# A change to a kernel

A Trainium2 kernel in raw Bass. Each change is traced through the code before it is run; then its result is given, and at the end why.

## The inputs

From the reference program:

~~~python
kernel_name = 'mk_dlrm_tower_d1_rec_r8_7a28a4'
~~~

The reference program's inputs, by name, type and shape:

~~~text
dense_ctx: float32 [512, 16]
ids: int32 [512, 26]
tbl_0: float32 [1250, 32]
tbl_1: float32 [125000, 32]
tbl_2: float32 [125000, 32]
tbl_3: float32 [1250, 32]
tbl_4: float32 [1000, 32]
tbl_5: float32 [1000, 32]
tbl_6: float32 [12500, 32]
tbl_7: float32 [12500, 32]
tbl_8: float32 [1250, 32]
tbl_9: float32 [1250, 32]
tbl_10: float32 [1250, 32]
tbl_11: float32 [1250, 32]
tbl_12: float32 [125000, 32]
tbl_13: float32 [1000, 32]
tbl_14: float32 [125000, 32]
tbl_15: float32 [1000, 32]
tbl_16: float32 [12500, 32]
tbl_17: float32 [12500, 32]
tbl_18: float32 [1250, 32]
tbl_19: float32 [1250, 32]
tbl_20: float32 [125000, 32]
tbl_21: float32 [125000, 32]
tbl_22: float32 [1250, 32]
tbl_23: float32 [125000, 32]
tbl_24: float32 [1000, 32]
tbl_25: float32 [1000, 32]
W_top1: float32 [272, 512]
b_top1: float32 [512]
W_top2: float32 [512, 256]
b_top2: float32 [256]
W_top3: float32 [256, 1]
L0_rec_W1: float32 [128, 26, 26]
L0_rec_b1: float32 [128]
L0_rec_W2: float32 [128, 128, 26]
L0_rec_b2: float32 [128]
~~~

## The kernel

This version passes the check below.

~~~python
from contextlib import ExitStack
import concourse.bass as bass
from concourse import mybir
F32 = mybir.dt.float32
U32 = mybir.dt.uint32
ALU = mybir.AluOpType
ACT = mybir.ActivationFunctionType
def dlrm_cin_tower(nc, dense_ctx, ids, tables, w_top1, b_top1, w_top2, b_top2, w_top3, w1, b1, w2, b2, out):
    P = 128
    BATCH, FIELDS = ids.shape
    K = tables[0].shape[1]
    H1, H2 = w1.shape[0], w2.shape[0]
    DENSE = dense_ctx.shape[1]
    TOP1, TOP2 = w_top2.shape
    TILES = BATCH // P
    QUADS = P // K
    BL = P // QUADS
    C = FIELDS // 2
    ND = C // 2 + 1
    WRAP = ND - 1
    LIN = C + WRAP
    PAIRS = ND * C
    ROWS = LIN + PAIRS
    COLS = FIELDS + 1
    GROUP = 4
    GROUPS = BL // GROUP
    EXT = 2 * C - 1
    CW = 2 * ROWS + 1
    MID1 = TOP1 // P
    MID2 = TOP2 // P
    CROSS = C * C
    PER_BANK = 512 // P
    assert (P, K, H1, H2) == (128, 32, 128, 128) and FIELDS == 2 * C and C % 2 == 1 and ROWS <= P
    with ExitStack() as ctx:
        def sb(name, shape, dt=F32):
            return ctx.enter_context(nc.sbuf_tensor(name, shape, dt))
        def bank(name):
            return ctx.enter_context(nc.psum_tensor(name, [P, 512], F32))
        def sem(name):
            return ctx.enter_context(nc.semaphore(name))
        ids_sb = sb("ids_sb", [P, TILES, FIELDS], U32)
        rows_sb = sb("rows_sb", [P, TILES, FIELDS * K])
        feat = sb("feat", [P, 2, 2, ROWS, BL])
        diag = sb("diag", [P, 2, BL, QUADS, COLS])
        mom = sb("mom", [ROWS, COLS, 2, P])
        coef = sb("coef", [P, FIELDS, CW])
        coefT = sb("coefT", [ROWS, FIELDS, 2, P])
        startup = feat[:, 1].rearrange("p c r b -> p (c r b)")
        w2_nat = startup[:, 0:H1 * FIELDS].rearrange("h (m l) -> h m l", l=FIELDS)
        w2T = startup[:, H1 * FIELDS:2 * H1 * FIELDS].rearrange("m (l h) -> m l h", l=FIELDS)
        w1_sb = sb("w1_sb", [P, FIELDS, FIELDS])
        w1s = sb("w1s", [P, CW])
        cross = sb("cross", [P, 2, EXT, C])
        bsum = sb("bsum", [P, 2, ROWS])
        bsumT = sb("bsumT", [ROWS, 2, P])
        w1T = sb("w1T", [ROWS, 2, P])
        crossT = sb("crossT", [C, C, P])
        ident = sb("ident", [P, P])
        bias_in = sb("bias_in", [P, 2])
        bias_z = sb("bias_z", [P, 2])
        dense_sb = sb("dense_sb", [P, TILES, DENSE])
        denseT = sb("denseT", [32, BATCH])
        wt1 = sb("wt1", [P, 2, TOP1])
        wt1d = sb("wt1d", [DENSE + 1, TOP1])
        wt2 = sb("wt2", [P, MID1, TOP2])
        wt3 = sb("wt3", [P, MID2])
        bt2 = sb("bt2", [P, MID2])
        z_sb = sb("z_sb", [P, 2, P])
        h1_sb = sb("h1_sb", [P, MID1 * P])
        h2_sb = sb("h2_sb", [P, MID2, P])
        y_sb = sb("y_sb", [1, BATCH])
        ring = [bank(f"ring{i}") for i in range(4)]
        z_ps = bank("z_ps")
        h1_ps = bank("h1_ps")
        h2_ps = bank("h2_ps")
        y_ps = bank("y_ps")
        s_ids = sem("s_ids")
        s_w1 = sem("s_w1")
        s_w2 = sem("s_w2")
        s_dense = sem("s_dense")
        s_top = sem("s_top")
        s_rows = [sem(f"s_rows{t}") for t in range(TILES)]
        s_zero = sem("s_zero")
        s_w1s = sem("s_w1s")
        s_w2T_pe = sem("s_w2T_pe")
        s_w2T = sem("s_w2T")
        s_own_pe = sem("s_own_pe")
        s_own = sem("s_own")
        s_other_pe = sem("s_other_pe")
        s_other = sem("s_other")
        s_bsum = sem("s_bsum")
        s_ct_pe = sem("s_ct_pe")
        s_ct_act = sem("s_ct_act")
        s_ct_dve = sem("s_ct_dve")
        s_dense_pe = sem("s_dense_pe")
        s_denseT = sem("s_denseT")
        s_fieldsT = sem("s_fieldsT")
        s_wrap = sem("s_wrap")
        s_pairs = sem("s_pairs")
        s_diag = sem("s_diag")
        s_mom_pe = sem("s_mom_pe")
        s_mom = sem("s_mom")
        s_z_pe = sem("s_z_pe")
        s_z = sem("s_z")
        s_h1_pe = sem("s_h1_pe")
        s_h1 = sem("s_h1")
        s_h2_pe = sem("s_h2_pe")
        s_h2 = sem("s_h2")
        s_y_pe = sem("s_y_pe")
        s_y = sem("s_y")
        s_out = sem("s_out")
        BANKS_W2T = -(-FIELDS // PER_BANK)
        OWN_PER_BANK = 2
        OTHER_PER_BANK = 3
        own_banks = [range(f, min(f + OWN_PER_BANK, FIELDS)) for f in range(0, FIELDS, OWN_PER_BANK)]
        other_banks = [range(f, min(f + OTHER_PER_BANK, FIELDS)) for f in range(0, FIELDS, OTHER_PER_BANK)]
        turns = [(coef[:, l, c * ROWS:(c + 1) * ROWS], ROWS, coefT[:, l, c, :])
                 for l in range(FIELDS) for c in range(2)]
        turn_banks = [(turns[n:n + PER_BANK], coefT[:, n // 2:n // 2 + PER_BANK // 2].rearrange(
            "r l c h -> r (l c h)")) for n in range(0, 2 * FIELDS, PER_BANK)]
        turn_banks.append(([(w1s[:, c * ROWS:(c + 1) * ROWS], ROWS, None) for c in range(2)],
                           w1T[:, :, :].rearrange("r c h -> r (c h)")))
        turn_banks.append(([(bsum[:, c, :], ROWS, None) for c in range(2)],
                           bsumT[:, :, :].rearrange("r c h -> r (c h)")))
        for l0 in range(0, C, PER_BANK):
            l1 = min(l0 + PER_BANK, C)
            turn_banks.append(([(cross[:, 0, WRAP:WRAP + C, l], C, None) for l in range(l0, l1)],
                               crossT[:, l0:l1, :].rearrange("i l h -> i (l h)")))
        def turned(eng, upto):
            eng.wait_ge(s_ct_act, (upto + 1) // 2)
            if upto // 2 > 0:
                eng.wait_ge(s_ct_dve, upto // 2)
        block = ctx.enter_context(nc.Block())
        @block.sync
        def _(sp):
            sp.dma_start(ids_sb[:, :, :], ids.bitcast(U32).rearrange("(t p) f -> p t f", p=P)).then_inc(s_ids, 16)
            sp.dma_start(w2_nat, w2).then_inc(s_w2, 16)
            sp.dma_start(w1_sb[:, :, :], w1).then_inc(s_w1, 16)
            with nc.allow_non_contiguous_dma(reason="a few hundred biases"):
                sp.dma_start(bias_in[:, 0:1], b1.rearrange("(p a) -> p a", a=1)).then_inc(s_w1, 16)
                sp.dma_start(bias_in[:, 1:2], b2.rearrange("(p a) -> p a", a=1)).then_inc(s_w1, 16)
                sp.dma_start(dense_sb[:, :, :], dense_ctx.rearrange("(t p) f -> p t f", p=P)).then_inc(s_dense, 16)
                sp.dma_start(wt1[:, :, :], w_top1[0:2 * P, :].rearrange("(c p) n -> p c n", p=P)).then_inc(s_top, 16)
                sp.dma_start(wt1d[0:DENSE, :], w_top1[2 * P:2 * P + DENSE, :]).then_inc(s_top, 16)
                sp.dma_start(wt1d[DENSE:DENSE + 1, :], b_top1.rearrange("(a n) -> a n", a=1)).then_inc(s_top, 16)
                sp.dma_start(wt2[:, :, :], w_top2.rearrange("(c p) n -> p c n", p=P)).then_inc(s_top, 16)
                sp.dma_start(wt3[:, :], w_top3.rearrange("(c p) a -> p (c a)", p=P)).then_inc(s_top, 16)
                sp.dma_start(bt2[:, :], b_top2.rearrange("(c p) -> p c", p=P)).then_inc(s_top, 16)
            sp.wait_ge(s_y, 1)
            sp.dma_start(out.rearrange("b a -> a b"), y_sb[:, :]).then_inc(s_out, 16)
            sp.wait_ge(s_out, 16)
        @block.gpsimd
        def _(pool):
            nc.gpsimd.memset(ident[:, :], 0.0).then_inc(s_zero, 1)
            pool.wait_ge(s_zero, 1)
            nc.gpsimd.affine_select(out=ident[:, :], in_=ident[:, :], compare_op=ALU.not_equal, fill=1.0, base=0,
                                    pattern=[[-1, P]], channel_multiplier=1).then_inc(s_zero, 1)
            pool.wait_ge(s_ids, 16)
            for t in range(TILES):
                for f in range(FIELDS):
                    nc.gpsimd.indirect_dma_start(
                        rows_sb[:, t, f * K:(f + 1) * K], None, tables[f],
                        bass.IndirectOffsetOnAxis(ap=ids_sb[:, t, f:f + 1], axis=0)).then_inc(s_rows[t], 16)
        @block.scalar
        def _(act):
            def copy_diag(t):
                act.wait_ge(s_fieldsT, t + 1)
                if t == 0:
                    act.wait_ge(s_w1s, 2)
                if t >= 2:
                    act.wait_ge(s_mom_pe, 2 * GROUPS * (t - 1))
                for q in range(QUADS):
                    src = feat[q * K:(q + 1) * K, t % 2, :, 0:C, :]
                    dst = diag[q * K:(q + 1) * K, t % 2, :, q, 0:FIELDS].rearrange("p b (c i) -> p c i b", c=2)
                    nc.scalar.copy(dst, src).then_inc(s_diag, 1)
            def copy_moments(t):
                for n in range(2 * GROUPS):
                    c, g = divmod(n, GROUPS)
                    act.wait_ge(s_mom_pe, 2 * GROUPS * t + n + 1)
                    if n == 0 and t >= 1:
                        act.wait_ge(s_z_pe, t)
                    src = ring[n % 4][0:ROWS, 0:GROUP * QUADS * COLS].rearrange(
                        "r (b q l) -> r b q l", b=GROUP, q=QUADS)
                    dst = mom[:, :, c, :].rearrange("r l (q g b) -> r g b q l", q=QUADS, b=GROUP)[:, g]
                    nc.scalar.copy(dst, src).then_inc(s_mom, 1)
            def copy_z(t):
                act.wait_ge(s_z_pe, t + 1)
                if t >= 1:
                    act.wait_ge(s_h1_pe, t)
                for n in range(2):
                    nc.scalar.activation(z_sb[:, n, :], z_ps[:, n * P:(n + 1) * P], ACT.Identity,
                                         bias=bias_z[:, n:n + 1]).then_inc(s_z, 1)
            for n in range(BANKS_W2T):
                f0, f1 = n * PER_BANK, min((n + 1) * PER_BANK, FIELDS)
                act.wait_ge(s_w2T_pe, n + 1)
                nc.scalar.copy(w2T[:, f0:f1, :].rearrange("m l h -> m (l h)"),
                               ring[n % 4][:, 0:(f1 - f0) * P]).then_inc(s_w2T, 1)
            for n, fs in enumerate(own_banks):
                act.wait_ge(s_own_pe, n + 1)
                nc.scalar.copy(coef[:, fs[0]:fs[-1] + 1, :].rearrange("h l r -> h (l r)"),
                               ring[n % 4][:, 0:len(fs) * CW]).then_inc(s_own, 1)
            copy_diag(0)
            copy_moments(0)
            for n, (group, dst) in enumerate(turn_banks):
                if n % 2 == 0:
                    act.wait_ge(s_ct_pe, n + 1)
                    nc.scalar.copy(dst, ring[n % 4][0:group[0][1], 0:len(group) * P]).then_inc(s_ct_act, 1)
            for t in range(1, TILES):
                copy_diag(t)
                if t == 1:
                    act.wait_ge(s_w1s, 3)
                copy_z(t - 1)
                copy_moments(t)
            copy_z(TILES - 1)
        @block.vector
        def _(dve):
            nc.vector.memset(w1s[:, :], 0.0).then_inc(s_w1s, 1)
            nc.vector.memset(diag[:, :, :, :, :].rearrange("p u b q l -> p (u b q l)"), 0.0)
            nc.vector.memset(bsum[:, :, :], 0.0)
            nc.vector.memset(denseT[:, :], 1.0).then_inc(s_w1s, 1)
            dve.wait_ge(s_w1s, 2)
            for u in range(2):
                for q in range(QUADS):
                    last = nc.vector.memset(diag[q * K:(q + 1) * K, u, :, q, FIELDS], 1.0)
            dve.wait_ge(s_w1, 48)
            nc.vector.tensor_scalar(bias_z[:, :], bias_in[:, :], float(K), None, ALU.mult).then_inc(s_w1s, 1)
            pairs = w1s[:, 0:2 * ROWS].rearrange("m (c r) -> m c r", c=2)[:, :, LIN:ROWS].rearrange(
                "m c (d i) -> m d c i", d=ND)
            for c in range(2):
                for d in range(ND):
                    for i0, i1 in ((0, C - d), (C - d, C)):
                        if i0 == i1:
                            continue
                        j0 = (i0 + d) % C
                        n = i1 - i0
                        whole = w1_sb[:, :, :].rearrange("m i j -> m (i j)")
                        a = (c * C + i0) * FIELDS + c * C + j0
                        b = (c * C + j0) * FIELDS + c * C + i0
                        ij = whole[:, a:a + (n - 1) * (FIELDS + 1) + 1:FIELDS + 1]
                        ji = whole[:, b:b + (n - 1) * (FIELDS + 1) + 1:FIELDS + 1]
                        dst = pairs[:, d, c, i0:i1]
                        if d == 0:
                            nc.vector.tensor_copy(dst, ij)
                        else:
                            nc.vector.tensor_tensor(dst, ij, ji, ALU.add)
                x = slice(c * C, (c + 1) * C)
                y = slice((1 - c) * C, (2 - c) * C)
                nc.vector.tensor_tensor(cross[:, c, WRAP:WRAP + C, :], w1_sb[:, x, y],
                                        w1_sb[:, y, x].rearrange("m j i -> m i j"), ALU.add).then_inc(s_w1s, 1)
            nc.vector.tensor_copy(w1s[:, 2 * ROWS:CW], bias_in[:, 0:1]).then_inc(s_w1s, 1)
            dve.wait_ge(s_w1s, 5)
            for c in range(2):
                nc.vector.tensor_copy(cross[:, c, 0:WRAP, :], cross[:, c, C:C + WRAP, :])
                nc.vector.tensor_copy(cross[:, c, WRAP + C:EXT, :], cross[:, c, WRAP:2 * WRAP, :]).then_inc(s_w1s, 1)
            dve.wait_ge(s_dense_pe, 1)
            nc.vector.tensor_copy(denseT[0:DENSE, :], y_ps[0:DENSE, 0:BATCH]).then_inc(s_denseT, 1)
            def transpose_fields(t):
                dve.wait_ge(s_rows[t], 16 * FIELDS)
                if t == 1:
                    dve.wait_ge(s_other_pe, len(other_banks))
                if t >= 2:
                    dve.wait_ge(s_mom_pe, 2 * GROUPS * (t - 1))
                    dve.wait_ge(s_diag, QUADS * (t - 1))
                for c in range(2):
                    last = nc.vector.transpose(feat[:, t % 2, c, 0:C, :].rearrange("p i b -> p (i b)"),
                                               rows_sb[:, t, c * C * K:(c + 1) * C * K])
                last.then_inc(s_fieldsT, 1)
                dve.wait_ge(s_fieldsT, t + 1)
                nc.vector.tensor_copy(feat[:, t % 2, :, C:LIN, :], feat[:, t % 2, :, 0:WRAP, :]).then_inc(s_wrap, 1)
                dve.wait_ge(s_wrap, t + 1)
                for c in range(2):
                    f = feat[:, t % 2, c].rearrange("p r b -> p (r b)")
                    one = f[:, 0:C * BL].unsqueeze(1).to_broadcast([P, ND, C * BL])
                    dst = f[:, LIN * BL:ROWS * BL].rearrange("p (d ib) -> p d ib", d=ND)
                    win = f[:, 0:C * BL].unsqueeze(1)
                    two = bass.AP(win.tensor, win.offset, [list(win.ap[0]), [BL, ND], [1, C * BL]])
                    nc.vector.tensor_tensor(dst, one, two, ALU.mult).then_inc(s_pairs, 1)
            def relu1(t):
                dve.wait_ge(s_h1_pe, t + 1)
                if t >= 1:
                    dve.wait_ge(s_h2_pe, t)
                nc.vector.tensor_scalar(h1_sb[:, :], h1_ps[:, 0:MID1 * P], 0.0, None, ALU.max).then_inc(s_h1, 1)
            def relu2(t):
                dve.wait_ge(s_h2_pe, t + 1)
                if t >= 1:
                    dve.wait_ge(s_y_pe, t)
                for m in range(MID2):
                    nc.vector.tensor_scalar(h2_sb[:, m, :], h2_ps[:, m * P:(m + 1) * P], bt2[:, m:m + 1], 0.0,
                                            ALU.add, ALU.max).then_inc(s_h2, 1)
            for n, fs in enumerate(other_banks):
                dve.wait_ge(s_other_pe, n + 1)
                if n == 0:
                    dve.wait_ge(s_own, len(own_banks))
                for k, f in enumerate(fs):
                    c, a = divmod(f, C)
                    got = ring[n % 4][:, k * CROSS:(k + 1) * CROSS].rearrange("h (u l) -> h u l", u=C)
                    ls = slice((1 - c) * C, (2 - c) * C)
                    table = coef[:, ls, c * ROWS + LIN:(c + 1) * ROWS].rearrange("h l r -> h r l")
                    parts = [(table[:, a:a + C * (ND - 1) + 1:C, :], got[:, WRAP:, :])]
                    down = min(WRAP, a)
                    if down:
                        r0 = (C - 1) * 1 + a
                        parts.append((table[:, r0:r0 + (C - 1) * (down - 1) + 1:C - 1, :],
                                      got[:, WRAP - 1 - (down - 1):WRAP, :][:, ::-1, :]))
                    if down < WRAP:
                        r0 = (C - 1) * (down + 1) + C + a
                        cnt = WRAP - down
                        parts.append((table[:, r0:r0 + (C - 1) * (cnt - 1) + 1:C - 1, :],
                                      got[:, 0:cnt, :][:, ::-1, :]))
                    for dst, src in parts:
                        last = nc.vector.tensor_tensor(dst, dst, src, ALU.add)
                    last.then_inc(s_other, 1)
                    dve.wait_ge(s_other, f + 1)
            for c in range(2):
                last = nc.vector.tensor_copy(bsum[:, c, 0:C], coef[:, c * C:(c + 1) * C, 2 * ROWS])
            last.then_inc(s_bsum, 1)
            transpose_fields(0)
            for n, (group, dst) in enumerate(turn_banks):
                if n % 2 == 1:
                    dve.wait_ge(s_ct_pe, n + 1)
                    nc.vector.tensor_copy(dst, ring[n % 4][0:group[0][1], 0:len(group) * P]).then_inc(s_ct_dve, 1)
            for t in range(1, TILES):
                transpose_fields(t)
                if t == 1:
                    dve.wait_ge(s_top, 96)
                relu1(t - 1)
                relu2(t - 1)
            relu1(TILES - 1)
            relu2(TILES - 1)
            dve.wait_ge(s_y_pe, TILES)
            nc.vector.tensor_copy(y_sb[:, :], y_ps[0:1, 0:BATCH]).then_inc(s_y, 1)
        @block.tensor
        def _(pe):
            pe.wait_ge(s_zero, 2)
            pe.wait_ge(s_w2, 16)
            for n in range(BANKS_W2T):
                if n >= 4:
                    pe.wait_ge(s_w2T, n - 3)
                for k, f in enumerate(range(n * PER_BANK, min((n + 1) * PER_BANK, FIELDS))):
                    last = nc.tensor.transpose(ring[n % 4][:, k * P:(k + 1) * P], w2_nat[:, :, f], ident[:, :])
                last.then_inc(s_w2T_pe, 1)
            pe.wait_ge(s_dense, 16)
            for t in range(TILES):
                last = nc.tensor.transpose(y_ps[0:DENSE, t * P:(t + 1) * P], dense_sb[:, t, :], ident[:, :])
            last.then_inc(s_dense_pe, 1)
            pe.wait_ge(s_w2T, BANKS_W2T)
            pe.wait_ge(s_w1s, 6)
            for n, fs in enumerate(own_banks):
                if n >= 4:
                    pe.wait_ge(s_own, n - 3)
                for k, f in enumerate(fs):
                    last = nc.tensor.matmul(ring[n % 4][:, k * CW:(k + 1) * CW], w2T[:, f, :], w1s[:, :],
                                            start=True, stop=True)
                last.then_inc(s_own_pe, 1)
            pe.wait_ge(s_own, len(own_banks))
            pe.wait_ge(s_w1s, 8)
            for n, fs in enumerate(other_banks):
                if n >= 4:
                    pe.wait_ge(s_other, OTHER_PER_BANK * (n - 3))
                for k, f in enumerate(fs):
                    c, a = divmod(f, C)
                    last = nc.tensor.matmul(ring[n % 4][:, k * CROSS:(k + 1) * CROSS], w2T[:, f, :],
                                            cross[:, c, a:a + C, :].rearrange("m x l -> m (x l)"),
                                            start=True, stop=True)
                last.then_inc(s_other_pe, 1)
            pe.wait_ge(s_other, FIELDS)
            def moments(t):
                pe.wait_ge(s_diag, QUADS * (t + 1))
                for n in range(2 * GROUPS):
                    c, g = divmod(n, GROUPS)
                    pe.wait_ge(s_pairs, 2 * t + c + 1)
                    if n >= 4 or t >= 1:
                        pe.wait_ge(s_mom, 2 * GROUPS * t + n - 3)
                    for b in range(GROUP):
                        s = g * GROUP + b
                        last = nc.tensor.matmul(ring[n % 4][0:ROWS, b * QUADS * COLS:(b + 1) * QUADS * COLS],
                                                feat[:, t % 2, c, :, s],
                                                diag[:, t % 2, s].rearrange("p q l -> p (q l)"),
                                                start=True, stop=True)
                    last.then_inc(s_mom_pe, 1)
            def contract(t):
                pe.wait_ge(s_mom, 2 * GROUPS * (t + 1))
                if t >= 1:
                    pe.wait_ge(s_z, 2 * t)
                z1 = [(w1T[:, c, :], mom[:, FIELDS, c, :]) for c in range(2)]
                z1 += [(crossT[:, l, :], mom[0:C, C + l, 0, :]) for l in range(C)]
                z2 = [(bsumT[:, c, :], mom[:, FIELDS, c, :]) for c in range(2)]
                z2 += [(coefT[:, l, c, :], mom[:, l, c, :]) for l in range(FIELDS) for c in range(2)]
                for n, terms in enumerate((z1, z2)):
                    for k, (w, m) in enumerate(terms):
                        last = nc.tensor.matmul(z_ps[:, n * P:(n + 1) * P], w, m,
                                                start=(k == 0), stop=(k == len(terms) - 1))
                last.then_inc(s_z_pe, 1)
            def mlp(t):
                if t == 0:
                    pe.wait_ge(s_top, 96)
                    pe.wait_ge(s_denseT, 1)
                pe.wait_ge(s_z, 2 * (t + 1))
                if t >= 1:
                    pe.wait_ge(s_h1, t)
                for m in range(MID1):
                    terms = [(wt1[:, n, m * P:(m + 1) * P], z_sb[:, n, :]) for n in range(2)]
                    terms.append((wt1d[:, m * P:(m + 1) * P], denseT[0:DENSE + 1, t * P:(t + 1) * P]))
                    for k, (w, x) in enumerate(terms):
                        last = nc.tensor.matmul(h1_ps[:, m * P:(m + 1) * P], w, x, start=(k == 0), stop=(k == 2))
                last.then_inc(s_h1_pe, 1)
                pe.wait_ge(s_h1, t + 1)
                if t >= 1:
                    pe.wait_ge(s_h2, MID2 * t)
                for m in range(MID2):
                    for k in range(MID1):
                        last = nc.tensor.matmul(h2_ps[:, m * P:(m + 1) * P], wt2[:, k, m * P:(m + 1) * P],
                                                h1_sb[:, k * P:(k + 1) * P], start=(k == 0), stop=(k == MID1 - 1))
                last.then_inc(s_h2_pe, 1)
                pe.wait_ge(s_h2, MID2 * (t + 1))
                for m in range(MID2):
                    last = nc.tensor.matmul(y_ps[0:1, t * P:(t + 1) * P], wt3[:, m:m + 1], h2_sb[:, m, :],
                                            start=(m == 0), stop=(m == MID2 - 1))
                last.then_inc(s_y_pe, 1)
            moments(0)
            pe.wait_ge(s_mom, 2 * GROUPS)
            pe.wait_ge(s_bsum, 1)
            for n, (group, dst) in enumerate(turn_banks):
                if n >= 4:
                    pe.wait_ge(s_ct_act if n % 2 == 0 else s_ct_dve, (n - 4) // 2 + 1)
                for k, (src, rows, _) in enumerate(group):
                    last = nc.tensor.transpose(ring[n % 4][0:rows, k * P:(k + 1) * P], src, ident[:, :])
                last.then_inc(s_ct_pe, 1)
            turned(pe, len(turn_banks))
            contract(0)
            for t in range(1, TILES):
                moments(t)
                mlp(t - 1)
                contract(t)
            mlp(TILES - 1)
_TABLES = [f"tbl_{i}" for i in range(26)]
_INS = ["dense_ctx", "ids", *_TABLES, "W_top1", "b_top1", "W_top2", "b_top2", "W_top3",
        "L0_rec_W1", "L0_rec_b1", "L0_rec_W2", "L0_rec_b2"]
def kernel(**inputs):
    import numpy as _np
    import concourse.bacc as _bacc
    from concourse import mybir as _mybir
    from concourse.bass_utils import run_bass_kernel_spmd as _run
    nc = _bacc.Bacc("TRN2", target_bir_lowering=False, num_devices=1)
    arrays, args = {}, {}
    for name in _INS:
        a = _np.ascontiguousarray(inputs[name])
        arrays[f"in_{name}_dram"] = a
        args[name] = nc.dram_tensor(f"in_{name}_dram", a.shape, _mybir.dt.from_np(a.dtype), kind="ExternalInput").ap()
    batch = inputs["ids"].shape[0]
    out = nc.dram_tensor("out_0_dram", (batch, 1), _mybir.dt.float32, kind="ExternalOutput").ap()
    dlrm_cin_tower(nc, args["dense_ctx"], args["ids"], [args[n] for n in _TABLES], args["W_top1"], args["b_top1"],
                   args["W_top2"], args["b_top2"], args["W_top3"], args["L0_rec_W1"], args["L0_rec_b1"],
                   args["L0_rec_W2"], args["L0_rec_b2"], out)
    r = _run(nc, [arrays], core_ids=[0])
    return r.results[0]["out_0_dram"]
~~~

## The check

Each version is built for the chip and then run in the instruction-level simulator with its race detector on. The run must end, and the outputs must be finite and agree with the reference within bounds. A version can fail by a data race, a semaphore race, a deadlock, NaN or inf, wrong values, a read of memory that it has not written, or a refusal by the build. The simulator fills memory that was never written with NaN and refuses most reads of bytes that still belong to an earlier tile. The race detector takes semaphore waits and drains, with what follows from them, as order. Queue order serves between TensorE's matmuls and transposes, except in the row-tile case below; on another engine it does not order a compute instruction's write after an earlier compute instruction's read, whatever the distance. It also counts as data races, when nothing orders them, two engines on one PSUM bank and 32-partition quadrant, reads included; two matmuls from different row tiles of one tiling mode into one bank and quadrant; and two Pool instructions in which different Q7 cores both read or both write the same 16 partitions, the cores being counted from each operand's start partition. A wait on an engine's compute instruction covers its earlier compute instructions. Most reads of SBUF or PSUM bytes last written under another tensor's name are refused, padding included.

## Change 1, to the kernel above

~~~diff
--- before.py
+++ after.py
@@ -18,14 +18,16 @@
     C = FIELDS // 2
     ND = C // 2 + 1
     WRAP = ND - 1
-    LIN = C + WRAP
     PAIRS = ND * C
-    ROWS = LIN + PAIRS
+    LIN = -(-PAIRS // 32) * 32
+    ROWS = LIN + C
+    HALF = P // 2
     COLS = FIELDS + 1
     GROUP = 4
     GROUPS = BL // GROUP
     EXT = 2 * C - 1
-    CW = 2 * ROWS + 1
+    CW = 2 * PAIRS + 1
+    XG = -(-C // QUADS)
     MID1 = TOP1 // P
     MID2 = TOP2 // P
     CROSS = C * C
@@ -40,21 +42,25 @@
             return ctx.enter_context(nc.semaphore(name))
         ids_sb = sb("ids_sb", [P, TILES, FIELDS], U32)
         rows_sb = sb("rows_sb", [P, TILES, FIELDS * K])
-        feat = sb("feat", [P, 2, 2, ROWS, BL])
+        feat = sb("feat", [P, 2, 2, ROWS + WRAP, BL])
         diag = sb("diag", [P, 2, BL, QUADS, COLS])
-        mom = sb("mom", [ROWS, COLS, 2, P])
+        mom_x = sb("mom_x", [ROWS, 2, C + 1, P])
+        mom_s = sb("mom_s", [P, C, P])
+        mom_l = sb("mom_l", [P, XG, P])
         coef = sb("coef", [P, FIELDS, CW])
-        coefT = sb("coefT", [ROWS, FIELDS, 2, P])
+        coef_x = sb("coef_x", [PAIRS, 2, C, P])
+        coef_s = sb("coef_s", [P, C, P])
         startup = feat[:, 1].rearrange("p c r b -> p (c r b)")
         w2_nat = startup[:, 0:H1 * FIELDS].rearrange("h (m l) -> h m l", l=FIELDS)
         w2T = startup[:, H1 * FIELDS:2 * H1 * FIELDS].rearrange("m (l h) -> m l h", l=FIELDS)
         w1_sb = sb("w1_sb", [P, FIELDS, FIELDS])
         w1s = sb("w1s", [P, CW])
         cross = sb("cross", [P, 2, EXT, C])
-        bsum = sb("bsum", [P, 2, ROWS])
-        bsumT = sb("bsumT", [ROWS, 2, P])
-        w1T = sb("w1T", [ROWS, 2, P])
-        crossT = sb("crossT", [C, C, P])
+        cross_l = sb("cross_l", [P, XG * QUADS, 32])
+        bsum = sb("bsum", [P, P])
+        bsumT = sb("bsumT", [P, P])
+        w1T = sb("w1T", [PAIRS, 2, P])
+        crossT = sb("crossT", [P, XG, P])
         ident = sb("ident", [P, P])
         bias_in = sb("bias_in", [P, 2])
         bias_z = sb("bias_z", [P, 2])
@@ -70,10 +76,10 @@
         h2_sb = sb("h2_sb", [P, MID2, P])
         y_sb = sb("y_sb", [1, BATCH])
         ring = [bank(f"ring{i}") for i in range(4)]
-        z_ps = bank("z_ps")
+        z_ps = [bank(f"z{n + 1}_ps") for n in range(2)]
         h1_ps = bank("h1_ps")
         h2_ps = bank("h2_ps")
-        y_ps = bank("y_ps")
+        y_ps = h2_ps[0:1, MID2 * P:(MID2 + 1) * P]
         s_ids = sem("s_ids")
         s_w1 = sem("s_w1")
         s_w2 = sem("s_w2")
@@ -89,6 +95,9 @@
         s_other_pe = sem("s_other_pe")
         s_other = sem("s_other")
         s_bsum = sem("s_bsum")
+        s_fold = sem("s_fold")
+        s_gap = sem("s_gap")
+        s_lin = sem("s_lin")
         s_ct_pe = sem("s_ct_pe")
         s_ct_act = sem("s_ct_act")
         s_ct_dve = sem("s_ct_dve")
@@ -114,18 +123,48 @@
         OTHER_PER_BANK = 3
         own_banks = [range(f, min(f + OWN_PER_BANK, FIELDS)) for f in range(0, FIELDS, OWN_PER_BANK)]
         other_banks = [range(f, min(f + OTHER_PER_BANK, FIELDS)) for f in range(0, FIELDS, OTHER_PER_BANK)]
-        turns = [(coef[:, l, c * ROWS:(c + 1) * ROWS], ROWS, coefT[:, l, c, :])
-                 for l in range(FIELDS) for c in range(2)]
-        turn_banks = [(turns[n:n + PER_BANK], coefT[:, n // 2:n // 2 + PER_BANK // 2].rearrange(
-            "r l c h -> r (l c h)")) for n in range(0, 2 * FIELDS, PER_BANK)]
-        turn_banks.append(([(w1s[:, c * ROWS:(c + 1) * ROWS], ROWS, None) for c in range(2)],
-                           w1T[:, :, :].rearrange("r c h -> r (c h)")))
-        turn_banks.append(([(bsum[:, c, :], ROWS, None) for c in range(2)],
-                           bsumT[:, :, :].rearrange("r c h -> r (c h)")))
+        flat = lambda ap: ap.rearrange("r l h -> r (l h)")
+        turn_banks = []
+        for c in range(2):
+            for l0 in range(0, C, PER_BANK):
+                l1 = min(l0 + PER_BANK, C)
+                turn_banks.append(([coef[:, (1 - c) * C + l, c * PAIRS:(c + 1) * PAIRS] for l in range(l0, l1)], PAIRS,
+                                   flat(coef_x[:, c, l0:l1, :])))
         for l0 in range(0, C, PER_BANK):
             l1 = min(l0 + PER_BANK, C)
-            turn_banks.append(([(cross[:, 0, WRAP:WRAP + C, l], C, None) for l in range(l0, l1)],
-                               crossT[:, l0:l1, :].rearrange("i l h -> i (l h)")))
+            stacked = []
+            for l in range(l0, l1):
+                top = coef[:, l, 0:HALF].unsqueeze(1)
+                stacked.append(bass.AP(top.tensor, top.offset, [list(top.ap[0]), [C * CW + PAIRS, 2], [1, HALF]]))
+            turn_banks.append((stacked, P, flat(coef_s[:, l0:l1, :])))
+        turn_banks.append(([w1s[:, c * PAIRS:(c + 1) * PAIRS] for c in range(2)], PAIRS, flat(w1T[:, :, :])))
+        turn_banks.append(([cross_l[:, g * QUADS:(g + 1) * QUADS, :].rearrange("m j i -> m (j i)")
+                            for g in range(XG)], P, flat(crossT[:, :, :])))
+        turn_banks.append(([bsum[:, :]], P, bsumT[:, :]))
+        folds = []
+        def other_name(d, s):
+            down, up = (s, d - s) if s <= d else (C - s, s - d)
+            if s <= d:
+                names = [(down, 0, d), (up, s, 0)]
+            else:
+                names = [(up, d, 0), (down, s, d)]
+            return sorted(names, key=lambda n: n[0])
+        for d in range(HALF // C, ND):
+            for s in range(C):
+                for i in range(C):
+                    if d * C + i < HALF:
+                        continue
+                    d2, shift, l_shift = next(n for n in other_name(d, s) if n[0] * C + (i + n[1]) % C < HALF)
+                    folds.append((d, s, i, d2, (i + shift) % C, (i + l_shift) % C))
+        fold_steps = []
+        for d, s, i, d2, i2, l2 in folds:
+            src, dst = ((i + s) % C, d * C + i), (l2, d2 * C + i2)
+            if fold_steps:
+                s0, t0, n, key = fold_steps[-1]
+                if key == (d, s, d2) and src == (s0[0] + n, s0[1] + n) and dst == (t0[0] + n, t0[1] + n):
+                    fold_steps[-1] = (s0, t0, n + 1, key)
+                    continue
+            fold_steps.append((src, dst, 1, (d, s, d2)))
         def turned(eng, upto):
             eng.wait_ge(s_ct_act, (upto + 1) // 2)
             if upto // 2 > 0:
@@ -146,7 +185,7 @@
                 sp.dma_start(wt2[:, :, :], w_top2.rearrange("(c p) n -> p c n", p=P)).then_inc(s_top, 16)
                 sp.dma_start(wt3[:, :], w_top3.rearrange("(c p) a -> p (c a)", p=P)).then_inc(s_top, 16)
                 sp.dma_start(bt2[:, :], b_top2.rearrange("(c p) -> p c", p=P)).then_inc(s_top, 16)
-            sp.wait_ge(s_y, 1)
+            sp.wait_ge(s_y, TILES)
             sp.dma_start(out.rearrange("b a -> a b"), y_sb[:, :]).then_inc(s_out, 16)
             sp.wait_ge(s_out, 16)
         @block.gpsimd
@@ -166,7 +205,7 @@
             def copy_diag(t):
                 act.wait_ge(s_fieldsT, t + 1)
                 if t == 0:
-                    act.wait_ge(s_w1s, 2)
+                    act.wait_ge(s_zero, 4)
                 if t >= 2:
                     act.wait_ge(s_mom_pe, 2 * GROUPS * (t - 1))
                 for q in range(QUADS):
@@ -179,16 +218,22 @@
                     act.wait_ge(s_mom_pe, 2 * GROUPS * t + n + 1)
                     if n == 0 and t >= 1:
                         act.wait_ge(s_z_pe, t)
-                    src = ring[n % 4][0:ROWS, 0:GROUP * QUADS * COLS].rearrange(
-                        "r (b q l) -> r b q l", b=GROUP, q=QUADS)
-                    dst = mom[:, :, c, :].rearrange("r l (q g b) -> r g b q l", q=QUADS, b=GROUP)[:, g]
-                    nc.scalar.copy(dst, src).then_inc(s_mom, 1)
+                        act.wait_ge(s_lin, t)
+                    src = ring[n % 4][:, 0:GROUP * QUADS * COLS].rearrange("r (b q l) -> r b q l", b=GROUP, q=QUADS)
+                    samples = lambda ap: ap.rearrange("r l (q g b) -> r g b q l", q=QUADS, b=GROUP)[:, g]
+                    if c == 0:
+                        nc.scalar.copy(samples(mom_x[:, 0]), src[0:ROWS, :, :, C:COLS])
+                    else:
+                        nc.scalar.copy(samples(mom_x[:, 1, 0:C]), src[0:ROWS, :, :, 0:C])
+                        nc.scalar.copy(samples(mom_x[:, 1, C:C + 1]), src[0:ROWS, :, :, FIELDS:COLS])
+                    nc.scalar.copy(samples(mom_s[c * HALF:(c + 1) * HALF]),
+                                   src[0:HALF, :, :, c * C:(c + 1) * C]).then_inc(s_mom, 1)
             def copy_z(t):
                 act.wait_ge(s_z_pe, t + 1)
                 if t >= 1:
                     act.wait_ge(s_h1_pe, t)
                 for n in range(2):
-                    nc.scalar.activation(z_sb[:, n, :], z_ps[:, n * P:(n + 1) * P], ACT.Identity,
+                    nc.scalar.activation(z_sb[:, n, :], z_ps[n][:, 0:P], ACT.Identity,
                                          bias=bias_z[:, n:n + 1]).then_inc(s_z, 1)
             for n in range(BANKS_W2T):
                 f0, f1 = n * PER_BANK, min((n + 1) * PER_BANK, FIELDS)
@@ -201,59 +246,61 @@
                                ring[n % 4][:, 0:len(fs) * CW]).then_inc(s_own, 1)
             copy_diag(0)
             copy_moments(0)
-            for n, (group, dst) in enumerate(turn_banks):
+            for n, (group, rows, dst) in enumerate(turn_banks):
                 if n % 2 == 0:
                     act.wait_ge(s_ct_pe, n + 1)
-                    nc.scalar.copy(dst, ring[n % 4][0:group[0][1], 0:len(group) * P]).then_inc(s_ct_act, 1)
+                    nc.scalar.copy(dst, ring[n % 4][0:rows, 0:len(group) * P]).then_inc(s_ct_act, 1)
             for t in range(1, TILES):
                 copy_diag(t)
                 if t == 1:
-                    act.wait_ge(s_w1s, 3)
+                    act.wait_ge(s_w1s, 1)
                 copy_z(t - 1)
                 copy_moments(t)
             copy_z(TILES - 1)
         @block.vector
         def _(dve):
-            nc.vector.memset(w1s[:, :], 0.0).then_inc(s_w1s, 1)
-            nc.vector.memset(diag[:, :, :, :, :].rearrange("p u b q l -> p (u b q l)"), 0.0)
-            nc.vector.memset(bsum[:, :, :], 0.0)
-            nc.vector.memset(denseT[:, :], 1.0).then_inc(s_w1s, 1)
-            dve.wait_ge(s_w1s, 2)
+            nc.vector.memset(diag[:, :, :, :, :].rearrange("p u b q l -> p (u b q l)"), 0.0).then_inc(s_zero, 1)
+            dve.wait_ge(s_zero, 3)
             for u in range(2):
                 for q in range(QUADS):
                     last = nc.vector.memset(diag[q * K:(q + 1) * K, u, :, q, FIELDS], 1.0)
+            last.then_inc(s_zero, 1)
             dve.wait_ge(s_w1, 48)
             nc.vector.tensor_scalar(bias_z[:, :], bias_in[:, :], float(K), None, ALU.mult).then_inc(s_w1s, 1)
-            pairs = w1s[:, 0:2 * ROWS].rearrange("m (c r) -> m c r", c=2)[:, :, LIN:ROWS].rearrange(
-                "m c (d i) -> m d c i", d=ND)
+            whole = w1_sb[:, :, :].rearrange("m i j -> m (i j)")
+            clique_step = C * (FIELDS + 1)
+            def diagonal(i0, j0, n):
+                at = whole[:, i0 * FIELDS + j0:].unsqueeze(1)
+                return bass.AP(at.tensor, at.offset, [list(at.ap[0]), [clique_step, 2], [FIELDS + 1, n]])
+            for d in range(ND):
+                for i0, i1 in ((0, C - d), (C - d, C)):
+                    if i0 == i1:
+                        continue
+                    j0 = (i0 + d) % C
+                    dst = w1s[:, 0:2 * PAIRS].rearrange("m (c r) -> m c r", c=2)[:, :, d * C + i0:d * C + i1]
+                    if d == 0:
+                        nc.vector.tensor_copy(dst, diagonal(i0, j0, i1 - i0))
+                    else:
+                        nc.vector.tensor_tensor(dst, diagonal(i0, j0, i1 - i0), diagonal(j0, i0, i1 - i0), ALU.add)
+            nc.vector.tensor_copy(w1s[:, 2 * PAIRS:CW], bias_in[:, 0:1]).then_inc(s_w1s, 1)
             for c in range(2):
-                for d in range(ND):
-                    for i0, i1 in ((0, C - d), (C - d, C)):
-                        if i0 == i1:
-                            continue
-                        j0 = (i0 + d) % C
-                        n = i1 - i0
-                        whole = w1_sb[:, :, :].rearrange("m i j -> m (i j)")
-                        a = (c * C + i0) * FIELDS + c * C + j0
-                        b = (c * C + j0) * FIELDS + c * C + i0
-                        ij = whole[:, a:a + (n - 1) * (FIELDS + 1) + 1:FIELDS + 1]
-                        ji = whole[:, b:b + (n - 1) * (FIELDS + 1) + 1:FIELDS + 1]
-                        dst = pairs[:, d, c, i0:i1]
-                        if d == 0:
-                            nc.vector.tensor_copy(dst, ij)
-                        else:
-                            nc.vector.tensor_tensor(dst, ij, ji, ALU.add)
                 x = slice(c * C, (c + 1) * C)
                 y = slice((1 - c) * C, (2 - c) * C)
                 nc.vector.tensor_tensor(cross[:, c, WRAP:WRAP + C, :], w1_sb[:, x, y],
                                         w1_sb[:, y, x].rearrange("m j i -> m i j"), ALU.add).then_inc(s_w1s, 1)
-            nc.vector.tensor_copy(w1s[:, 2 * ROWS:CW], bias_in[:, 0:1]).then_inc(s_w1s, 1)
-            dve.wait_ge(s_w1s, 5)
+            dve.wait_ge(s_w1s, 4)
             for c in range(2):
                 nc.vector.tensor_copy(cross[:, c, 0:WRAP, :], cross[:, c, C:C + WRAP, :])
                 nc.vector.tensor_copy(cross[:, c, WRAP + C:EXT, :], cross[:, c, WRAP:2 * WRAP, :]).then_inc(s_w1s, 1)
+            nc.vector.memset(cross_l[:, :, :], 0.0)
+            nc.vector.memset(bsum[:, :], 0.0)
+            nc.vector.memset(mom_l[:, :, :], 0.0)
+            nc.vector.memset(denseT[:, :], 1.0).then_inc(s_w1s, 1)
+            nc.vector.memset(feat[:, 0, :, PAIRS:LIN, :], 0.0).then_inc(s_gap, 1)
+            dve.wait_ge(s_w1s, 7)
+            nc.vector.tensor_copy(cross_l[:, 0:C, 0:C], cross[:, 0, WRAP:WRAP + C, :].rearrange("m i l -> m l i"))
             dve.wait_ge(s_dense_pe, 1)
-            nc.vector.tensor_copy(denseT[0:DENSE, :], y_ps[0:DENSE, 0:BATCH]).then_inc(s_denseT, 1)
+            nc.vector.tensor_copy(denseT[0:DENSE, :], h1_ps[0:DENSE, 0:BATCH]).then_inc(s_denseT, 1)
             def transpose_fields(t):
                 dve.wait_ge(s_rows[t], 16 * FIELDS)
                 if t == 1:
@@ -261,20 +308,33 @@
                 if t >= 2:
                     dve.wait_ge(s_mom_pe, 2 * GROUPS * (t - 1))
                     dve.wait_ge(s_diag, QUADS * (t - 1))
+                if t == 1:
+                    nc.vector.memset(feat[:, 1, :, PAIRS:LIN, :], 0.0).then_inc(s_gap, 1)
                 for c in range(2):
-                    last = nc.vector.transpose(feat[:, t % 2, c, 0:C, :].rearrange("p i b -> p (i b)"),
+                    last = nc.vector.transpose(feat[:, t % 2, c, LIN:ROWS, :].rearrange("p i b -> p (i b)"),
                                                rows_sb[:, t, c * C * K:(c + 1) * C * K])
                 last.then_inc(s_fieldsT, 1)
                 dve.wait_ge(s_fieldsT, t + 1)
-                nc.vector.tensor_copy(feat[:, t % 2, :, C:LIN, :], feat[:, t % 2, :, 0:WRAP, :]).then_inc(s_wrap, 1)
+                nc.vector.tensor_copy(feat[:, t % 2, :, ROWS:ROWS + WRAP, :],
+                                      feat[:, t % 2, :, LIN:LIN + WRAP, :]).then_inc(s_wrap, 1)
                 dve.wait_ge(s_wrap, t + 1)
                 for c in range(2):
                     f = feat[:, t % 2, c].rearrange("p r b -> p (r b)")
-                    one = f[:, 0:C * BL].unsqueeze(1).to_broadcast([P, ND, C * BL])
-                    dst = f[:, LIN * BL:ROWS * BL].rearrange("p (d ib) -> p d ib", d=ND)
-                    win = f[:, 0:C * BL].unsqueeze(1)
-                    two = bass.AP(win.tensor, win.offset, [list(win.ap[0]), [BL, ND], [1, C * BL]])
-                    nc.vector.tensor_tensor(dst, one, two, ALU.mult).then_inc(s_pairs, 1)
+                    one = f[:, LIN * BL:ROWS * BL].unsqueeze(1)
+                    two = bass.AP(one.tensor, one.offset, [list(one.ap[0]), [BL, ND], [1, C * BL]])
+                    dst = f[:, 0:PAIRS * BL].rearrange("p (d ib) -> p d ib", d=ND)
+                    nc.vector.tensor_tensor(dst, one.to_broadcast([P, ND, C * BL]), two, ALU.mult).then_inc(s_pairs, 1)
+            def copy_lin(t):
+                dve.wait_ge(s_mom, 2 * GROUPS * (t + 1))
+                if t >= 1:
+                    dve.wait_ge(s_z_pe, t)
+                for j in range(QUADS):
+                    n = len(range(j, C, QUADS))
+                    nc.vector.tensor_copy(mom_l[32 * j:32 * j + C, 0:n, :], mom_x[LIN:ROWS, 0, j:C:QUADS, :])
+                for c in range(2):
+                    q = 32 * (1 + c)
+                    last = nc.vector.tensor_copy(mom_l[q:q + C, XG - 1, :], mom_x[LIN:ROWS, c, C, :])
+                last.then_inc(s_lin, 1)
             def relu1(t):
                 dve.wait_ge(s_h1_pe, t + 1)
                 if t >= 1:
@@ -295,7 +355,7 @@
                     c, a = divmod(f, C)
                     got = ring[n % 4][:, k * CROSS:(k + 1) * CROSS].rearrange("h (u l) -> h u l", u=C)
                     ls = slice((1 - c) * C, (2 - c) * C)
-                    table = coef[:, ls, c * ROWS + LIN:(c + 1) * ROWS].rearrange("h l r -> h r l")
+                    table = coef[:, ls, c * PAIRS:(c + 1) * PAIRS].rearrange("h l r -> h r l")
                     parts = [(table[:, a:a + C * (ND - 1) + 1:C, :], got[:, WRAP:, :])]
                     down = min(WRAP, a)
                     if down:
@@ -312,23 +372,41 @@
                     last.then_inc(s_other, 1)
                     dve.wait_ge(s_other, f + 1)
             for c in range(2):
-                last = nc.vector.tensor_copy(bsum[:, c, 0:C], coef[:, c * C:(c + 1) * C, 2 * ROWS])
+                q = 32 * (1 + c)
+                last = nc.vector.tensor_copy(bsum[:, q:q + C], coef[:, c * C:(c + 1) * C, 2 * PAIRS])
             last.then_inc(s_bsum, 1)
+            def folded(l, row, n):
+                at = coef[:, l, row:].unsqueeze(1)
+                return bass.AP(at.tensor, at.offset, [list(at.ap[0]), [C * CW + PAIRS, 2], [CW + 1, n]])
+            def fold():
+                before = None
+                done = 0
+                for (l1, r1), (l2, r2), n, key in fold_steps:
+                    if before is not None and key != before:
+                        dve.wait_ge(s_fold, done)
+                    before = key
+                    nc.vector.tensor_tensor(folded(l2, r2, n), folded(l2, r2, n), folded(l1, r1, n),
+                                            ALU.add).then_inc(s_fold, 1)
+                    done += 1
+            fold()
             transpose_fields(0)
-            for n, (group, dst) in enumerate(turn_banks):
+            for n, (group, rows, dst) in enumerate(turn_banks):
                 if n % 2 == 1:
                     dve.wait_ge(s_ct_pe, n + 1)
-                    nc.vector.tensor_copy(dst, ring[n % 4][0:group[0][1], 0:len(group) * P]).then_inc(s_ct_dve, 1)
+                    nc.vector.tensor_copy(dst, ring[n % 4][0:rows, 0:len(group) * P]).then_inc(s_ct_dve, 1)
+            copy_lin(0)
+            def finish(t):
+                relu1(t)
+                relu2(t)
+                dve.wait_ge(s_y_pe, t + 1)
+                nc.vector.tensor_copy(y_sb[:, t * P:(t + 1) * P], y_ps).then_inc(s_y, 1)
             for t in range(1, TILES):
                 transpose_fields(t)
                 if t == 1:
                     dve.wait_ge(s_top, 96)
-                relu1(t - 1)
-                relu2(t - 1)
-            relu1(TILES - 1)
-            relu2(TILES - 1)
-            dve.wait_ge(s_y_pe, TILES)
-            nc.vector.tensor_copy(y_sb[:, :], y_ps[0:1, 0:BATCH]).then_inc(s_y, 1)
+                finish(t - 1)
+                copy_lin(t)
+            finish(TILES - 1)
         @block.tensor
         def _(pe):
             pe.wait_ge(s_zero, 2)
@@ -341,10 +419,10 @@
                 last.then_inc(s_w2T_pe, 1)
             pe.wait_ge(s_dense, 16)
             for t in range(TILES):
-                last = nc.tensor.transpose(y_ps[0:DENSE, t * P:(t + 1) * P], dense_sb[:, t, :], ident[:, :])
+                last = nc.tensor.transpose(h1_ps[0:DENSE, t * P:(t + 1) * P], dense_sb[:, t, :], ident[:, :])
             last.then_inc(s_dense_pe, 1)
             pe.wait_ge(s_w2T, BANKS_W2T)
-            pe.wait_ge(s_w1s, 6)
+            pe.wait_ge(s_w1s, 2)
             for n, fs in enumerate(own_banks):
                 if n >= 4:
                     pe.wait_ge(s_own, n - 3)
@@ -353,7 +431,7 @@
                                             start=True, stop=True)
                 last.then_inc(s_own_pe, 1)
             pe.wait_ge(s_own, len(own_banks))
-            pe.wait_ge(s_w1s, 8)
+            pe.wait_ge(s_w1s, 6)
             for n, fs in enumerate(other_banks):
                 if n >= 4:
                     pe.wait_ge(s_other, OTHER_PER_BANK * (n - 3))
@@ -366,6 +444,8 @@
             pe.wait_ge(s_other, FIELDS)
             def moments(t):
                 pe.wait_ge(s_diag, QUADS * (t + 1))
+                if t <= 1:
+                    pe.wait_ge(s_gap, t + 1)
                 for n in range(2 * GROUPS):
                     c, g = divmod(n, GROUPS)
                     pe.wait_ge(s_pairs, 2 * t + c + 1)
@@ -374,7 +454,7 @@
                     for b in range(GROUP):
                         s = g * GROUP + b
                         last = nc.tensor.matmul(ring[n % 4][0:ROWS, b * QUADS * COLS:(b + 1) * QUADS * COLS],
-                                                feat[:, t % 2, c, :, s],
+                                                feat[:, t % 2, c, 0:ROWS, s],
                                                 diag[:, t % 2, s].rearrange("p q l -> p (q l)"),
                                                 start=True, stop=True)
                     last.then_inc(s_mom_pe, 1)
@@ -382,14 +462,17 @@
                 pe.wait_ge(s_mom, 2 * GROUPS * (t + 1))
                 if t >= 1:
                     pe.wait_ge(s_z, 2 * t)
-                z1 = [(w1T[:, c, :], mom[:, FIELDS, c, :]) for c in range(2)]
-                z1 += [(crossT[:, l, :], mom[0:C, C + l, 0, :]) for l in range(C)]
-                z2 = [(bsumT[:, c, :], mom[:, FIELDS, c, :]) for c in range(2)]
-                z2 += [(coefT[:, l, c, :], mom[:, l, c, :]) for l in range(FIELDS) for c in range(2)]
-                for n, terms in enumerate((z1, z2)):
+                z1 = [(w1T[:, c, :], mom_x[0:PAIRS, c, C, :]) for c in range(2)]
+                z2 = [(coef_x[:, c, l, :], mom_x[0:PAIRS, c, l, :]) for c in range(2) for l in range(C)]
+                z2 += [(coef_s[:, l, :], mom_s[:, l, :]) for l in range(C)]
+                lin1 = [(crossT[:, g, :], mom_l[:, g, :]) for g in range(XG)]
+                lin2 = [(bsumT[:, :], mom_l[:, XG - 1, :])]
+                for n, terms, linear in ((0, z1, False), (1, z2, False), (0, lin1, True), (1, lin2, True)):
+                    if linear:
+                        pe.wait_ge(s_lin, t + 1)
                     for k, (w, m) in enumerate(terms):
-                        last = nc.tensor.matmul(z_ps[:, n * P:(n + 1) * P], w, m,
-                                                start=(k == 0), stop=(k == len(terms) - 1))
+                        last = nc.tensor.matmul(z_ps[n][:, 0:P], w, m, start=(k == 0 and not linear),
+                                                stop=(k == len(terms) - 1 and linear))
                 last.then_inc(s_z_pe, 1)
             def mlp(t):
                 if t == 0:
@@ -406,7 +489,7 @@
                 last.then_inc(s_h1_pe, 1)
                 pe.wait_ge(s_h1, t + 1)
                 if t >= 1:
-                    pe.wait_ge(s_h2, MID2 * t)
+                    pe.wait_ge(s_y, t)
                 for m in range(MID2):
                     for k in range(MID1):
                         last = nc.tensor.matmul(h2_ps[:, m * P:(m + 1) * P], wt2[:, k, m * P:(m + 1) * P],
@@ -414,16 +497,17 @@
                 last.then_inc(s_h2_pe, 1)
                 pe.wait_ge(s_h2, MID2 * (t + 1))
                 for m in range(MID2):
-                    last = nc.tensor.matmul(y_ps[0:1, t * P:(t + 1) * P], wt3[:, m:m + 1], h2_sb[:, m, :],
+                    last = nc.tensor.matmul(y_ps, wt3[:, m:m + 1], h2_sb[:, m, :],
                                             start=(m == 0), stop=(m == MID2 - 1))
                 last.then_inc(s_y_pe, 1)
             moments(0)
             pe.wait_ge(s_mom, 2 * GROUPS)
             pe.wait_ge(s_bsum, 1)
-            for n, (group, dst) in enumerate(turn_banks):
+            pe.wait_ge(s_fold, len(fold_steps))
+            for n, (group, rows, dst) in enumerate(turn_banks):
                 if n >= 4:
                     pe.wait_ge(s_ct_act if n % 2 == 0 else s_ct_dve, (n - 4) // 2 + 1)
-                for k, (src, rows, _) in enumerate(group):
+                for k, src in enumerate(group):
                     last = nc.tensor.transpose(ring[n % 4][0:rows, k * P:(k + 1) * P], src, ident[:, :])
                 last.then_inc(s_ct_pe, 1)
             turned(pe, len(turn_banks))
~~~

### Trace

1. The hunks in order.
   - Shapes: `LIN`, `ROWS`, `HALF`, `CW`, `XG`.
   - SBUF: `feat` grows. `mom` splits into `mom_x/s/l`, and `coefT` into `coef_x/s`. `cross_l` is new; `bsum`, `bsumT`, `w1T`, `crossT` are reshaped.
   - PSUM: `z_ps` becomes two banks and `y_ps` moves into `h2_ps`.
   - Semaphores: `s_fold`, `s_gap`, `s_lin` are new.
   - Tables: `turn_banks` is rebuilt; `folds` and `fold_steps` are added.
   - SP waits `s_y >= TILES`.
   - ACT: `copy_diag(0)` waits `s_zero >= 4`; `copy_moments` and `copy_z` are rewritten.
   - DVE: the diag memset now increments `s_zero`, with a wait at 3 and an increment to 4. `s_w1s` is renumbered. Gap memsets, the new field layout, `copy_lin`, `fold` and `finish` are added.
   - PE: the dense transposes go to `h1_ps`. The `s_w1s` waits become 2 and 6. `s_gap`, `s_lin`, `s_fold` waits appear, and `s_y` replaces `s_h2`.

2. Constants. `C=13`, `ND=7`, `WRAP=6`, `PAIRS=91`, `LIN=96`, `ROWS=109`, `CW=183`, `XG=4`, `QUADS=4`, `BL=32`, `GROUPS=8`, `COLS=27`.

3. Space. In bytes per partition, `feat` goes from 56320 to 58880 and the moments from 27648 to 23040. `coef` goes from 22984 to 19032 and its transposes from 26624 to 19968. `crossT` falls from 6656 to 2048 and `cross_l` adds 2048. The total shrinks. PSUM holds 4 ring banks, 2 z banks, h1 and h2, which makes 8. `startup` has 2·115·32 = 7360 elements against the 6656 used.

4. Is `feat` fully written before the moments matmul? It reads rows 0:109. Rows 0:91 come from the products, 96:109 from the transposes, and 91:96 from the gap memset. `moments(0)` waits `s_gap >= 1` and `moments(1)` waits 2. For slot 1 the memset follows `s_other_pe`, so the last w2T reads are over. Rows 109:115 are written by the wrap copy, and `s_wrap` is awaited before the product. This closes.

5. `s_w1s` counts: bias 1, w1s 2, cross 3 and 4, extensions 5 and 6, denseT 7. PE waits 2 for `w1s` and 6 for `cross`, and DVE waits 7 before `cross_l` and the later `bsum` writes. All increments come from DVE in order. The turn of `cross_l` is covered by the later `s_bsum` and `s_fold` waits.

6. Linear terms. For l = 4g + j, `crossT` row 32j meets `mom_l[32j:32j+13, g]`. For l = 12, j = 0 and g = 3. Column `XG-1` also holds the sums at partitions 32 and 64, where `cross_l[13]` and `cross_l[14]` are zero. `bsum` is nonzero only at 32:45 and 64:77. Starts 0, 32, 64 and 96 are quadrant starts. From `t = 1` on, `mom_l` is rewritten only after `s_z_pe`, and `mom_x` is overwritten only after `s_lin`. The values agree.

7. Accumulation. z1 and z2 have a bank each, so the linear matmuls with `start=False` add to their own open group. The Trainium skill's PSUM page says a second `first_mm` in the same bank and quadrant would clear the bits; here none intervenes. The y group starts in `h2_ps` only after relu2, through `s_h2 >= MID2*(t+1)`. The next h2 group waits `s_y >= t`, so the y copy is finished.

8. Folds run for d = 4, 5, 6 where d·13 + i >= 64. The first case is d = 4, i = 12 (row 64). At s = 0 the names are (0,0,4) and (4,0,0), so it goes to d2 = 0, row 12. At a change of key, DVE waits `s_fold`, and PE waits for the full length. `coef_s` then reads rows 0:64 of both cliques at stride `C*CW+PAIRS`, matching `mom_s`. No mismatch appears.

9. `s_zero`. Before the change only Pool incremented it: `memset(ident)` to 1, `pool.wait_ge(s_zero, 1)`, `affine_select(...)` to 2, with `pe.wait_ge(s_zero, 2)` before the first transpose. The change adds `nc.vector.memset(diag...).then_inc(s_zero, 1)` with no wait before it. No hunk touches the Pool wait or the PE wait. Can the old waits now be met by the wrong increments?

10. Take Pool's wait at 1. The contributors not ordered behind it are Pool's ident memset and DVE's diag memset. If DVE arrives first, the value is 1 and `affine_select` may start while ident is still being zeroed. The Trainium skill's GPSIMD page says consecutive Pool instructions are no barrier between the Q7 cores, and the check wants a wait for this in-place read. Nothing else supplies it.

11. Take PE's wait at 2. The three increments are the ident memset, `affine_select` and the diag memset. The pair ident memset plus diag memset reaches 2 with `affine_select` unfinished, so `transpose(..., w2_nat[:, :, f], ident[:, :])` may read an all-zero or partial identity. `s_w2 >= 16` comes from a DMA and says nothing about Pool. No other wait on PE closes this.

12. The other users of `s_zero`: DVE's `wait_ge(s_zero, 3)` needs all three increments and the fourth comes after it, so it is determined. ACT's wait at 4 is likewise complete. Only the waits at 1 and 2 are ambiguous.

13. Does timing hide it? The diag memset covers 2·32·4·27 = 6912 elements, about 7.2 µs at one element per cycle. The 128-element ident work on Pool probably ends earlier, so values in the run would likely be right. The race detector takes only semaphore waits and drains, with what follows from them, as order here, though, and no edge orders the DVE increment after Pool's wait.

14. Weighing. Layout, sums, banks and the remaining counts close. The fault is on `s_zero`: two engines increment it unordered while partial thresholds 1 and 2 are awaited. It is present on every schedule and is met at Pool's first wait. The possible data race on `ident` is its consequence, and the wait met by differing increments is the first form. The forecast is a semaphore race, with a data race on `ident` as the nearest alternative.

Verdict before the run: it fails with a semaphore race (chance of passing: 4 in 100).

### Result

The version was refused by the build.

~~~text
AssertionError: matmul: the stationary operand (lhsT) lowers to [[4758, 128], [2470, 2], [1, 64]], which must be a [K, M] pattern with exactly one free dimension (got 3 dims including the partition dim); slice or rearrange lhsT so its free dims merge (the compiler back end: "RHS AP can only have one free dimension")
  line 536, in kernel: dlrm_cin_tower(nc, args["dense_ctx"], args["ids"], [args[n] for n in _TABLES], args["W_top1"], args["b_top1"],
  line 410, in dlrm_cin_tower: @block.tensor
  line 511, in _: last = nc.tensor.transpose(ring[n % 4][0:rows, k * P:(k + 1) * P], src, ident[:, :])
~~~

## Trying a fix

The message says that the stationary operand has two free dimensions. Its 2470 is C*CW+PAIRS = 13*183+91, its 64 is HALF, and 4758 = 26*183 is one row of `coef`. The change's `stacked.append(bass.AP(...))` joins two cliques in one operand, and their distance admits no merged step. A repair has to place both 64-column halves next to each other before the transpose; a staging tile filled after the folds does so and leaves the 128-row transpose as planned. Two other slips would follow. `s_zero` mixes Pool and DVE increments (steps 9 to 11), so DVE needs its own semaphore. `copy_diag` still reads `0:C` of `feat`, which now holds products, while the fields lie in `LIN:ROWS`.

~~~diff
--- before.py
+++ after.py
@@ -51,4 +51,5 @@
         coef_x = sb("coef_x", [PAIRS, 2, C, P])
         coef_s = sb("coef_s", [P, C, P])
+        coef_p = sb("coef_p", [P, C, P])
         startup = feat[:, 1].rearrange("p c r b -> p (c r b)")
         w2_nat = startup[:, 0:H1 * FIELDS].rearrange("h (m l) -> h m l", l=FIELDS)
@@ -98,4 +99,5 @@
         s_fold = sem("s_fold")
         s_gap = sem("s_gap")
+        s_edge = sem("s_edge")
         s_lin = sem("s_lin")
         s_ct_pe = sem("s_ct_pe")
@@ -133,9 +135,5 @@
         for l0 in range(0, C, PER_BANK):
             l1 = min(l0 + PER_BANK, C)
-            stacked = []
-            for l in range(l0, l1):
-                top = coef[:, l, 0:HALF].unsqueeze(1)
-                stacked.append(bass.AP(top.tensor, top.offset, [list(top.ap[0]), [C * CW + PAIRS, 2], [1, HALF]]))
-            turn_banks.append((stacked, P, flat(coef_s[:, l0:l1, :])))
+            turn_banks.append(([coef_p[:, l, :] for l in range(l0, l1)], P, flat(coef_s[:, l0:l1, :])))
         turn_banks.append(([w1s[:, c * PAIRS:(c + 1) * PAIRS] for c in range(2)], PAIRS, flat(w1T[:, :, :])))
         turn_banks.append(([cross_l[:, g * QUADS:(g + 1) * QUADS, :].rearrange("m j i -> m (j i)")
@@ -206,9 +204,9 @@
                 act.wait_ge(s_fieldsT, t + 1)
                 if t == 0:
-                    act.wait_ge(s_zero, 4)
+                    act.wait_ge(s_edge, 2)
                 if t >= 2:
                     act.wait_ge(s_mom_pe, 2 * GROUPS * (t - 1))
                 for q in range(QUADS):
-                    src = feat[q * K:(q + 1) * K, t % 2, :, 0:C, :]
+                    src = feat[q * K:(q + 1) * K, t % 2, :, LIN:ROWS, :]
                     dst = diag[q * K:(q + 1) * K, t % 2, :, q, 0:FIELDS].rearrange("p b (c i) -> p c i b", c=2)
                     nc.scalar.copy(dst, src).then_inc(s_diag, 1)
@@ -260,10 +258,10 @@
         @block.vector
         def _(dve):
-            nc.vector.memset(diag[:, :, :, :, :].rearrange("p u b q l -> p (u b q l)"), 0.0).then_inc(s_zero, 1)
-            dve.wait_ge(s_zero, 3)
+            nc.vector.memset(diag[:, :, :, :, :].rearrange("p u b q l -> p (u b q l)"), 0.0).then_inc(s_edge, 1)
+            dve.wait_ge(s_edge, 1)
             for u in range(2):
                 for q in range(QUADS):
                     last = nc.vector.memset(diag[q * K:(q + 1) * K, u, :, q, FIELDS], 1.0)
-            last.then_inc(s_zero, 1)
+            last.then_inc(s_edge, 1)
             dve.wait_ge(s_w1, 48)
             nc.vector.tensor_scalar(bias_z[:, :], bias_in[:, :], float(K), None, ALU.mult).then_inc(s_w1s, 1)
@@ -390,4 +388,8 @@
                     done += 1
             fold()
+            dve.wait_ge(s_fold, len(fold_steps))
+            for c in range(2):
+                nc.vector.tensor_copy(coef_p[:, :, c * HALF:(c + 1) * HALF],
+                                      coef[:, c * C:(c + 1) * C, c * PAIRS:c * PAIRS + HALF]).then_inc(s_fold, 1)
             transpose_fields(0)
             for n, (group, rows, dst) in enumerate(turn_banks):
@@ -504,5 +506,5 @@
             pe.wait_ge(s_mom, 2 * GROUPS)
             pe.wait_ge(s_bsum, 1)
-            pe.wait_ge(s_fold, len(fold_steps))
+            pe.wait_ge(s_fold, len(fold_steps) + 2)
             for n, (group, rows, dst) in enumerate(turn_banks):
                 if n >= 4:
~~~

Each `coef_p[:, l, :]` has one free dimension of 128 elements, and PE waits for both staging copies. The tile takes 6656 bytes, less than the change freed. Pool alone now increments `s_zero`, and `copy_diag` reads the fields. The remaining risk lies in the folds' diagonal patterns, the shifted partition copies and the open z groups. Their index arithmetic was recounted and closes, so a pass is more likely than not. Chance of passing: 80 in 100.

The patched version passed the check.

The pass confirms that the staged operand builds and that the three mends together give right values without a race; the patched version was not run on a chip. It cures the fault for the check and keeps the stacked transpose. It gives up 6656 bytes per partition for `coef_p`, two DVE copies and a wait for the last folds. Placing the halves next to each other is one repair and not the only possible one, as the try's "has to" suggests: each half, such as `coef[:, l, 0:HALF]`, is a plain slice with one free dimension and could be the source of a transpose of its own. Neither the `s_zero` mend nor the `copy_diag` mend was tested alone.

## Why change 1 failed

The builder requires a stationary operand to have exactly one free dimension, and `nc.tensor.transpose` passes its source as that operand. Two runs of 64 elements merge only where the outer step is 64. Before the change every turn source was a plain slice with one free dimension, some of them strided, such as `cross[:, 0, WRAP:WRAP + C, l]`.

On a chip. The build refuses this version, so no program exists and nothing reaches a chip.

The trace in hindsight. Step 8 checked which values the stacked source delivers and assumed its shape legal as a stationary operand. Step 14 therefore ranked a race above a build refusal.

The race of steps 9 to 14 was never run. By the code the extra `s_zero` increment does leave the waits at 1 and 2 ambiguous, and the patched version moves it to `s_edge`. Step 10 leaned wrongly on the GPSIMD page: its warning concerns partitions that a different core wrote, while both `ident` instructions start at partition 0.

Step 4 looked only at the moments matmul. No step visited `src = feat[q * K:(q + 1) * K, t % 2, :, 0:C, :]` in `copy_diag`, which still read rows that now hold products, with no wait on `s_pairs`. Step 14's claim that layout and sums close was therefore false as well. The patched version reads `LIN:ROWS`.

To carry over. Outside `perf_mode=DoubleRow`, when a change hands TensorE an access pattern with two free dims of more than one element each, hand-built or not, as the stationary operand (a transpose's source here), compare the outer step with the inner run length times the inner step: unless they are equal the free dims do not merge and the build refuses. When a tensor's rows are re-laid, recheck every reader of the old rows.
